# A change to a kernel

A Trainium2 kernel in raw Bass. Each change is traced through the code before it is run; then its result is given, and at the end why.

## The inputs

From the reference program:

~~~python
kernel_name = 'mk_adj_resnorm_d4_adj_r2_9172c1'
~~~

The reference program's inputs, by name, type and shape:

~~~text
x: float32 [4096, 128]
adj: float32 [4096, 4096]
L0_gnn_kernel: float32 [128, 128]
L0_gnn_bias: float32 [128]
L0_gnn_beta: float32 [4096]
L1_gnn_W1: float32 [128, 20]
L1_gnn_b1: float32 [20]
L1_gnn_W2: float32 [20, 20]
L1_gnn_b2: float32 [20]
L1_gnn_W3: float32 [20, 128]
L1_gnn_b3: float32 [128]
L2_gnn_W: float32 [128, 128]
L2_gnn_b: float32 [128]
L3_gnn_W_l: float32 [128, 128]
L3_gnn_W_r: float32 [128, 128]
L3_gnn_W_h: float32 [128, 128]
L3_gnn_W_g: float32 [128, 128]
L3_gnn_gamma: float32 [1]
~~~

## The kernel

This version passes the check below. Parts that the changes do not touch are left out, as marked.

~~~python
from contextlib import ExitStack
import numpy as np
from collections import namedtuple
import concourse.bass as bass
from concourse import mybir
F32 = mybir.dt.float32
F32R = mybir.dt.float32r
ALU = mybir.AluOpType
ACT = mybir.ActivationFunctionType
AX_X = mybir.AxisListType.X
P = 128
N = 4096
D = 128
H = 20
HA = H + 1
NB = N // P
CB = 4
CW = CB * P
NC = NB // CB
GB = 2
NG = NB // GB
TW = GB * CW
NSWEEP = 6
NARROW = (1, 2, 3)
FLAT = (0, 1, 2, 3)
S4, S5 = 4, 5
RAW = 8
HL = 4
XP = 4
EPS = 1e-5
SQRT_GUARD = 1e-8
GQ = N // CW
KP = NB // 2
PW = 2 * CW
NT = GQ * KP
SUB_AT = 18
# ... lines 37 to 43 stand in the diff
    "h1": (1, 2), "dinv0": (0,), "deg": (0,), "inv": (0,), "dg2": (0,), "t1": (0, 3, 4),
    "resid": (0, 3), "b3": (3,), "lb": (3,), "bst": (0, 3, 4), "agg": (0, 3, 4), "var": (0, 3, 4), "std": (0, 3, 4),
    "rc": (0, 3, 4), "rstd": (0, 3, 4), "norm": (0, 3, 4), "xt": (0, 3), "ht": (5,), "uw": (0, 1, 2),
    "vw": (3,), "xfin": (5,), "mm1": range(6), "rr": (0,), "mm2": (1, 2), "tx": (0, 3), "mu": (0, 3),
}
def summed(s):
    return "t1" if s == 4 else "resid"
def done(stage, s, r):
    return r + (1 + NC * sum(q < s for q in STAGES[stage]))
ORDER = (tuple(range(NC)), tuple(reversed(range(NC))), tuple(range(NC)), tuple(reversed(range(NC))))
AHEAD = (1, 2, 2)
LATE = (0, 1, 2, 3)
FILL = {4: (4, 5), 5: (5,)}
KEPT = tuple((c, c + 1) if c + 1 < NC else (c, c - 1) for c in range(NC))
Item = namedtuple("Item", "d h kept fused seq")
def row(s, r):
    return ORDER[s][r] if s in FLAT else r
def joined(s, c, d):
    return s < len(AHEAD) and used(s, c, d) and ORDER[s].index(c) - ORDER[s].index(d) >= AHEAD[s]
# ... lines 63 to 66 left out
def order_of(s, c):
# ... lines 68 to 70 left out
    if s == 0:
# ... lines 72 to 76 left out
        last = [c - 1]
    else:
        last = [d for d in (c + 1, c - 1, c) if d in mine and d in KEPT[c]]
        if s == 1:
            mine.reverse()
    mine = [d for d in mine if d not in last] + last
# ... lines 83 to 120 left out
def sums_through(c, n):
    return sum(len(PLAIN[q]) - 1 for q in range(c)) + max(PLAIN[c].index(n), 1)
def split_no_0(c, n):
    return SPLIT_LIST.index((c, n))
STORES = [(s, r) for s in FLAT for r in range(NC) if any(i.fused for i in ITEMS[s, r])]
def row_end(s, r):
    return [(q, t) for q, t in sorted(ITEMS) if q == 0 or ITEMS[q, t][-1].kept].index((s, r)) + 1
def stored(s, c):
    return STORES.index((s, ORDER[s].index(c))) + 1 if (s, ORDER[s].index(c)) in STORES else 0
def same_bank(s, r):
    return max((n + 1 for n, (q, t) in enumerate(STORES) if (q, t) < (s, r) and t % 2 == r % 2), default=0)
def build(nc, adj_s, x_dram, beta_in, ident_in, comb_in, w, out):
    with ExitStack() as ctx:
        def sb(name, shape, dt=F32, on=ctx):
            return on.enter_context(nc.sbuf_tensor(name, shape, dt))
# ... lines 136 to 141 left out
        w1 = sb("w1", [P, H])
        w2 = sb("w2", [H, H])
        w3 = sb("w3", [P, D])
        w_l2 = sb("w_l2", [P, D])
        w_q, w_k, w_h, w_g = (sb(n, [P, D]) for n in ("w_q", "w_k", "w_h", "w_g"))
        bias0 = sb("bias0", [P, D])
        bias3, bias_l2 = sb("bias3", [P, D]), sb("bias_l2", [P, D])
        b1, b2 = sb("b1", [H, 1]), sb("b2", [H, 1])
        gamma = sb("gamma", [P, 1])
        beta = sb("beta", [P, NB])
        dinv = sb("dinv", [P, NB])
        sq, deg, inv, dg2 = (sb(n, [P, CB]) for n in ("sq", "deg", "inv", "dg2"))
        stats = sb("stats", [P, CB, 6])
        mv = sb("mv", [P, CB, 2])
        ve, std, rstd, nmr = (sb(n, [P, CB]) for n in ("ve", "std", "rstd", "nmr"))
# ... lines 157 to 162 stand in the diff
        v = sb("v", [P, NB * D])
        with ExitStack() as narrow:
            h_a = sb("h_a", [P, NB * HA], F32, narrow)
        o_s = sb("o_s", [P, CW])
        o_s_rest = sb("o_s_rest", [P, NB * HA - CW])
        with ExitStack() as narrow:
            kept_x = sb("kept_x", [P, 4, TW], F32, narrow)
        with ExitStack() as early:
            t0_hi = sb("t0_hi", [P, HL, TW], F32R, early)
        xf = sb("xf", [P, NB * D])
        with ExitStack() as swp:
            with ExitStack() as narrow:
                kept_s = sb("kept_s", [P, 4, TW], F32, narrow)
            st_hi = sb("st_hi", [P, NB * D], F32R, swp)
            with ExitStack() as narrow:
                kept_l = sb("kept_l", [P, 4, TW], F32, narrow)
            st_lo = sb("st_lo", [P, NB * D], F32R, swp)
            raw = sb("raw", [P, RAW, TW], F32, swp)
            with ExitStack() as narrow:
# ... lines 182 to 184 left out
            with ExitStack() as narrow:
                kept_e = sb("kept_e", [P, 4, TW], F32, narrow)
            with ExitStack() as early:
                x_hi = sb("x_hi", [P, NB * D], F32R, early)
            st5_hi = sb("st5_hi", [P, NB * D], F32R, swp)
            with ExitStack() as early:
                x_lo = sb("x_lo", [P, NB * D], F32R, early)
            with ExitStack() as narrow:
                kept_late = sb("kept_late", [P, 4, TW], F32, narrow)
            st5_lo = sb("st5_lo", [P, NB * D], F32R, swp)
            sums = sb("sums", [P, NC, CW], F32, swp)
            at = sb("at", [P, CW], F32, swp)
            xb = sb("xb", [P, CW], F32, swp)
            xt = sb("xt", [P, CW], F32, swp)
            xs = sb("xs", [P, CW], F32, swp)
            bx = sb("bx", [P, CW], F32, swp)
            rsum = sb("rsum", [P, TW], F32, swp)
# ... lines 202 to 210 stand in the diff
                ring = sb("ring", [P, RING, PW], F32, plain)
            ring_lo = sb("ring_lo", [P, RING, PW], F32R, att)
            bt = sb("bt", [P, CW], F32, att)
            q_hi = sb("q_hi", [P, 2, CW], F32R, att)
            q_lo = sb("q_lo", [P, 2, CW], F32R, att)
            k0_hi = sb("k0_hi", [P, CW], F32R, att)
            k0_lo = sb("k0_lo", [P, CW], F32R, att)
            m4, lrec, lg = (sb(n, [P, CB], F32, att) for n in ("m4", "lrec", "lg"))
            stats_a = sb("stats_a", [P, CB, 6], F32, att)
            ve_a, std_a, rstd_a, nmr_a = (sb(n, [P, NB], F32, att) for n in ("ve_a", "std_a", "rstd_a", "nmr_a"))
        h_b = rsum[:, 0:NB * H]
        row_folded = sums[:, 0, :]
        row_picker = comb[:, H:HA]
        w_t = bx
        w_qk, w_hg = k0, w_l2
        acc01 = ctx.enter_context(nc.psum_tensor("acc01", [P, PW], F32))
        acc = [acc01[:, 0:CW], acc01[:, CW:PW]]
        rs01 = ctx.enter_context(nc.psum_tensor("rs01", [P, PW], F32))
        e0, e1 = bank("e0"), bank("e1")
        e23 = ctx.enter_context(nc.psum_tensor("e23", [P, PW], F32))
        e2, e3 = e23[:, 0:CW], e23[:, CW:PW]
        ahead = [rs01[:, 0:CW], rs01[:, CW:PW]]
# ... lines 233 to 237 left out
        const_in, memset_done, out_done = sem("const_in"), sem("memset_done"), sem("out_done")
# ... lines 239 to 249 left out
        (wt_mm, wt_done, wt_mean, wt_scaled, wt_centred, qk_mm, qk_done, q_mm, q_hi_done,
         q_lo_done, k_hi_done, k_lo_done, v1_done, vh_done, vl_done, s_mm, s_copied, s_maxed,
         folded, mt_mm, m4_done, diag_done, row_mm, subbed, exped, ph_done, pl_done, pv_mm,
         bt_done, out_mm, lrec_done, lg_done, o1_done, o2_done, sa_done, mva_done, fin_ve,
         fin_std, fin_rc, fin_nmr, fin_x, fin_xa, l_mm) = (sem(n) for n in (
            "wt_mm wt_done wt_mean wt_scaled wt_centred qk_mm qk_done q_mm q_hi_done "
            "q_lo_done k_hi_done k_lo_done v1_done vh_done vl_done s_mm s_copied s_maxed "
            "folded mt_mm m4_done diag_done row_mm subbed exped ph_done pl_done pv_mm "
            "bt_done out_mm lrec_done lg_done o1_done o2_done sa_done mva_done fin_ve "
            "fin_std fin_rc fin_nmr fin_x fin_xa l_mm").split())
        def cols(t, c, width=CW):
            return t[:, c * width:(c + 1) * width] if isinstance(c, int) else t[:, bass.ds(c * width, width)]
# ... lines 262 to 298 left out
        def wait_slot(sp, s, c, g):
            if s == S4 and first(c) and g < RAW:
                sp.wait_ge(pe_tile, ring_through(T_WIDE - RAW + g))
            else:
                sp.wait_ge(lo_done, lo_no(s, c, g) - (RAW - 1))
        def wait_ring(sp, seq):
# ... lines 305 to 307 left out
            for c in range(NC):
                for n, i in enumerate(ITEMS[0, c]):
                    if i.seq == t:
                        if i.fused:
                            sp.wait_ge(pe_tile, JOINT_AT[c, n])
                            return
                        if (c, n) in SPLIT_LIST:
                            sp.wait_ge(lo_done, split_no_0(c, n) + 1)
                        else:
                            sp.wait_ge(pe_tile, SPLIT_AT[c, n])
                        sp.wait_ge(sum_done, sums_through(c, n))
                        return
            sp.wait_ge(pe_tile, ring_through(t))
# ... lines 321 to 325 left out
        def kept_tile(c, d, h):
            n = 2 * KEPT[c].index(d) + h
# ... lines 328 to 335 left out
                eng.wait_ge(raw_in[i.seq % RAW], 16 * (i.seq // RAW + 1))
            elif s == 0:
                eng.wait_ge(res_in, 64 * (c - len(LATE) + 1))
            elif s == 1 and c in LATE:
                eng.wait_ge(late_in[c], 64)
        def group(t, g):
            return t[:, g * GB * D:(g + 1) * GB * D]
        def block_of(t, b):
            return t[:, b * D:(b + 1) * D]
        def ticks(tick):
            for t in range(NT + LAG):
                tick(t)
        def slot(n):
            return ring[:, n % RING, :]
        def key_block(b):
            if b < CB:
# ... lines 352 to 360 stand in the diff
        TURNED = {r: [q for q in range(NC) if (q + 1 if q > 3 else q + 2) == r] for r in range(NC)}
        S4_PREPARED = {0: 2, 1: 1, 14: 0}
        LN_PARTS = ((0, NB - CB), (NB - CB, NB))
        ACT_FIRST, DVE_FIRST, ACT_SECOND = (0, 6), (6, 20), (20, NB - CB)
        DVE_LAST, ACT_LAST = (NB - CB, NB - 2), (NB - 2, NB)
        RESULT = (ACT_FIRST + ("fin_xa", 1), DVE_FIRST + ("fin_x", 1), ACT_SECOND + ("fin_xa", 2),
                  DVE_LAST + ("fin_x", 2), ACT_LAST + ("fin_xa", 3))
        def score_bank(t):
            return (rs01, e23, acc01)[t % 3] if t < KP - 1 else (e23, rs01)[t % 2]
        def same_bank_earlier(t):
            if t < 3:
                return None
            return t - 3 if t <= KP else t - 2
        def query_bank(i):
            return free_banks[(i - 1) % 2]
# ... lines 376 to 388 left out
        def h_blocks(s, c):
            if s == 2:
                return blocks(cols(h_b, c, CB * H))
            return blocks(cols(h_a, c, CB * HA))[:, :, 0:H]
        def alone(eng):
            eng.sem_inc(past_wait, 1)
        def wait_h(eng, s, d):
            eng.wait_ge(S["uw"], done("uw", s, ORDER[s].index(d)))
        block = ctx.enter_context(nc.Block())
        @block.sync
        def _(sp):
# ... lines 400 to 403 left out
            def load_kept(c):
                if c > len(LATE):
                    sp.wait_ge(res_in, 64 * (c - len(LATE)))
                for d in KEPT[c]:
                    for h in range(2):
                        sp.dma_start(kept_tile(c, d, h), tile(c, 2 * d + h)).then_inc(res_in, 16)
            def load_late():
                sp.wait_ge(pe_acc, NC)
                for c in reversed(LATE):
                    for d in KEPT[c]:
                        for h in range(2):
                            sp.dma_start(kept_tile(c, d, h), tile(c, 2 * d + h)).then_inc(late_in[c], 16)
            def flat(s, r):
# ... lines 417 to 419 left out
                for n, i in enumerate(ITEMS[s, r]):
                    g = 2 * i.d + i.h
                    if s == 0 and c == 0 and n % (NG // XP) == 0:
                        part_no = g * XP // NG
                        sp.dma_start(cols(x, part_no, NB * D // XP),
                                     cols(x_dram, part_no, NB * D // XP)).then_inc(x_in[part_no], 16)
                    if i.kept:
                        continue
                    if i.seq == first_of_1 + RAW:
                        load_late()
                    wait_ring(sp, i.seq)
                    sp.dma_start(raw[:, i.seq % RAW, :], tile(c, g)).then_inc(raw_in[i.seq % RAW], 16)
            first_of_1 = min(i.seq for r in range(NC) for i in ITEMS[1, r] if not i.kept)
            def step(s, c, par):
                if s in FLAT:
                    flat(s, c)
                    return
                for g in range(NG):
                    wait_slot(sp, s, c, g)
                    k = slot_no(s, c, g)
                    sp.dma_start(raw[:, k, :], tile(c, group_no(s, c, g))).then_inc(raw_in[k], 16)
            chunks(sp, step)
            for a, b, by, count in RESULT:
                sp.wait_ge({"fin_x": fin_x, "fin_xa": fin_xa}[by], count)
                sp.dma_start(out[:, a * D:b * D], v[:, a * D:b * D]).then_inc(out_done, 16)
            sp.wait_ge(out_done, 16 * len(RESULT))
        @block.gpsimd
        def _(pool):
            pool.wait_ge(first_in, 16 * len(consts_first))
            pool.wait_ge(x_in[0], 16)
            def keep_old_x(s, c):
                if s == 5:
                    if first(c):
                        pool.wait_ge(S[summed(4)], done(summed(4), 4, NC - 1))
                    else:
                        pool.wait_ge(S["xfin"], done("xfin", 5, c) - 1)
                        pool.wait_ge(S["mm1"], done("mm1", 5, c) - 1)
                    pool.wait_ge(S["norm"], done("norm", 4, NC - 1))
                else:
                    if not (s == 0 and first(c)):
                        pool.wait_ge(S[summed(s)], done(summed(s), s, c) - 1)
                    if s in (3, 4) and first(c):
                        pool.wait_ge(S["norm"], done("norm", {3: 0, 4: 3}[s], NC - 1))
# ... lines 463 to 465 left out
                if s == 0:
                    nc.gpsimd.tensor_tensor(blocks(xb[:, :]), blocks(cols(x, c)), over_blocks(bias0[:, :]),
                                            ALU.add).then_inc(S["xb"], 1)
                else:
                    nc.gpsimd.tensor_copy(xb[:, :], cols(x, row(s, c))).then_inc(S["xb"], 1)
            def first_row(c):
                for n in range(NG):
# ... lines 473 to 477 left out
                    if n == 5:
# ... lines 479 to 481 left out
                        nc.gpsimd.tensor_tensor(blocks(bx[:, :]), blocks(cols(x, c)), spread(cols(beta, c, CB)),
                                                ALU.mult).then_inc(S["bx"], 1)
            def step(s, c, par):
                if s == 0:
                    first_row(c)
                    return
                ps, pc = before(s, c)
                if ps in STAGES["xb"]:
                    keep_old_x(ps, pc)
            chunks(pool, step)
            keep_old_x(5, NC - 1)
            def add_one(j):
                part = cols(x, j, 2 * CW)
                nc.gpsimd.tensor_tensor(blocks(part, NC), blocks(part, NC),
                                        ones_f[:, :].unsqueeze(1).broadcast_to([P, NC, D]),
                                        ALU.add).then_inc(v1_done, 1)
# ... lines 498 to 511 stand in the diff
            def stationary_hi(d):
                act.wait_ge(S["vw"], done("vw", 3, ORDER[3].index(d)))
                nc.scalar.activation(cols(st_hi, d), cols(v, d), ACT.Copy).then_inc(st_hi_done, 1)
            def stationary5_hi(d):
                act.wait_ge(S["norm"], done("norm", 4, d))
                nc.scalar.activation(cols(st5_hi, d), cols(x, d), ACT.Copy).then_inc(st5_hi_done, 1)
            def evacuate(s, c, par):
                if s in NARROW:
                    return
                if s == 0:
                    act.wait_ge(pe_acc, c + 1)
                else:
                    act.wait_ge(pe_tile, tile_no(s, c, NG - 1) + 1)
                if not (s == 0 and first(c)):
                    act.wait_ge(S["mm1"], done("mm1", s, c) - 1)
                nc.scalar.activation(at[:, :], acc[par][:, :], ACT.Copy).then_inc(S["at"], 1)
            def store_ahead(s, r):
# ... lines 529 to 533 left out
                nc.scalar.activation(sums[:, row(s, r), :], ahead[r % 2], ACT.Copy).then_inc(sums_done, 1)
            def second(s, c):
# ... lines 536 to 542 left out
                elif s == 5:
                    act.wait_ge(S["mm1"], done("mm1", s, c))
                    nc.scalar.activation(cols(v, c), e2[:, :], ACT.Copy).then_inc(S["ht"], 1)
# ... lines 546 to 549 left out
            def normalise(s, c):
                if s in STAGES["norm"]:
                    act.wait_ge(S["rstd"], done("rstd", s, c))
                    here = cols(x, row(s, c))
                    for b in range(CB):
                        i = nc.scalar.activation(block_of(here, b), block_of(xs, b), ACT.Identity,
                                                 bias=nmr[:, b:b + 1], scale=rstd[:, b:b + 1])
                    i.then_inc(S["norm"], 1)
            def transposed(s, c):
                if s in STAGES["xt"]:
# ... lines 560 to 562 left out
                    nc.scalar.activation(xt[:, :], e2[:, :], ACT.Copy).then_inc(S["xt"], 1)
            def next_h(s, c):
                if s in STAGES["uw"]:
# ... lines 566 to 569 left out
                    nc.scalar.activation(h_blocks(s + 1, row(s, c)), blocks(e3[:, 0:CB * H]),
                                         ACT.Copy).then_inc(S["uw"], 1)
            def operand_hi(part):
                act.wait_ge(x_in[part], 16)
                nc.scalar.activation(cols(x_hi, part, NB * D // XP), cols(x, part, NB * D // XP),
                                     ACT.Copy).then_inc(x_hi_done, 1)
            def first_row(c):
                for n, i in enumerate(ITEMS[0, c]):
                    if c == 0 and n % (NG // XP) == 0:
                        operand_hi(n * XP // NG)
                    if n in SPLIT_0[c]:
# ... lines 581 to 584 left out
                        nc.scalar.activation(t0_hi[:, u % HL, :], tile_of(0, c, i), ACT.Copy).then_inc(hi_done, 1)
# ... lines 586 to 627 left out
            def step(s, c, par):
# ... lines 629 to 635 left out
                for g in range(NG):
# ... lines 637 to 646 left out
                    nc.scalar.activation(t_hi[:, g % HL, :], raw[:, k, :], ACT.Copy).then_inc(hi_done, 1)
# ... lines 648 to 659 left out
                if s == 5 and first(c):
                    act.wait_ge(wt_mm, 1)
                    nc.scalar.activation(w_t[:, 0:3 * D], e1[:, 0:3 * D], ACT.Copy).then_inc(wt_done, 1)
                if s == 5 and isinstance(c, int) and c == 1:
                    act.wait_ge(qk_mm, 1)
                    nc.scalar.activation(w_qk[:, :], e1[:, 0:D], ACT.Copy)
                    nc.scalar.activation(w_hg[:, :], e1[:, D:2 * D], ACT.Copy).then_inc(qk_done, 1)
                    nc.scalar.activation(k0_hi[:, :], cols(v, 0), ACT.Copy).then_inc(k_hi_done, 1)
                    query_hi(0)
            def keys_hi(c):
                act.wait_ge(S["ht"], done("ht", 5, c))
                nc.scalar.activation(cols(k_hi, c - 1), cols(v, c), ACT.Copy).then_inc(k_hi_done, 1)
            def query_hi(i):
                act.wait_ge(q_mm, i + 1)
                nc.scalar.activation(q_hi[:, i % 2, :], query_bank(i)[:, :], ACT.Copy).then_inc(q_hi_done, 1)
            for dst, src in consts_first:
                nc.scalar.dma_start(dst[:, :], src).then_inc(first_in, 16)
            chunks(act, step)
            evacuate(5, NC - 1, 1)
            def values_hi(j):
                k = SPLIT[j]
                act.wait_ge(v1_done, 2 * k * D // (2 * CW) + 1)
                nc.scalar.activation(v_hi[:, j, :], x[:, 2 * k * D:2 * (k + 1) * D], ACT.Copy).then_inc(vh_done, 1)
# ... lines 683 to 694 stand in the diff
                    act.wait_ge(pv_mm, t - RING + 1)
                nc.scalar.activation(slot(t), score_bank(t)[:, :], ACT.Copy).then_inc(s_copied, 1)
            def evacuate_weighted(i):
                act.wait_ge(pv_mm, (i + 1) * KP)
                if i > 0:
                    act.wait_ge(out_mm, i)
                nc.scalar.activation(bt[:, :], acc[i % 2][:, :], ACT.Copy).then_inc(bt_done, 1)
            def last_deviation(part):
                a, b = LN_PARTS[part]
                act.wait_ge(fin_ve, part + 1)
                nc.scalar.activation(std_a[:, a:b], ve_a[:, a:b], ACT.Sqrt).then_inc(fin_std, 1)
            def last_norm(part, a, b):
                act.wait_ge(fin_nmr, part + 1)
                for n in range(a, b):
                    i = nc.scalar.activation(block_of(v, n), block_of(xf, n), ACT.Identity,
                                             bias=nmr_a[:, n:n + 1], scale=rstd_a[:, n:n + 1])
                i.then_inc(fin_xa, 1)
            def tick(t):
                i, after = ends(t)
                if 0 <= t - EXP_AT < NT:
                    exponent(t - EXP_AT)
                if t < NT:
                    copy_scores(t)
                if t == 0:
                    second(5, NC - 1)
                if t == 2:
                    keys_hi(NC - 1)
                if i is not None and after == 1:
                    evacuate_weighted(i)
                if t < NT - KP and t % KP == KP - 6:
                    query_hi(t // KP + 1)
                if 11 <= t < 11 + NSPLIT:
                    values_hi(t - 11)
# ... lines 728 to 730 left out
            evacuate_weighted(GQ - 1)
# ... lines 732 to 735 left out
        def _(dve):
# ... lines 737 to 759 left out
            def operand_lo(part):
                dve.wait_ge(x_hi_done, part + 1)
                nc.vector.tensor_tensor(cols(x_lo, part, NB * D // XP), cols(x, part, NB * D // XP),
                                        cols(x_hi, part, NB * D // XP).bitcast(F32), ALU.subtract).then_inc(x_lo_done, 1)
# ... lines 764 to 768 left out
            def first_row(c):
                for n in range(NG):
# ... lines 771 to 774 left out
                    if n in PLAIN[c][1:]:
                        row_sum(c, PLAIN[c].index(n))
# ... lines 777 to 787 left out
            def stationary_lo(d):
                dve.wait_ge(st_hi_done, ORDER[3].index(d) + 1)
                nc.vector.tensor_tensor(cols(st_lo, d), cols(v, d), cols(st_hi, d).bitcast(F32),
                                        ALU.subtract).then_inc(st_lo_done, 1)
            def stationary5_lo(d):
                dve.wait_ge(st5_hi_done, d + 1)
                nc.vector.tensor_tensor(cols(st5_lo, d), cols(x, d), cols(st5_hi, d).bitcast(F32),
# ... lines 795 to 809 left out
            def degrees(s, c):
# ... lines 811 to 813 left out
                nc.vector.tensor_tensor(deg[:, :], e1[:, 0:CB], cols(beta, c, CB), ALU.add).then_inc(S["deg"], 1)
# ... lines 815 to 818 left out
                nc.vector.reciprocal(cols(dinv, c, CB), dg2[:, :]).then_inc(S["dinv0"], 1)
            def residual_1(s, c):
                if s in STAGES["t1"]:
# ... lines 822 to 836 left out
                    else:
                        dve.wait_ge(S["xb"], done("xb", s, c))
                        scale = cols(dinv, c, CB)
                        for b in range(CB):
                            i = nc.vector.scalar_tensor_tensor(
                                out=block_of(xs, b), in0=block_of(e0, b), scalar=scale[:, b:b + 1],
                                in1=block_of(xb, b), op0=ALU.mult, op1=ALU.add)
                        i.then_inc(S["t1"], 1)
            def residual_2(s, c):
# ... lines 846 to 853 left out
                elif s == 5:
                    dve.wait_ge(S["mm1"], done("mm1", s, c))
                    dve.wait_ge(S["xb"], done("xb", s, c))
                    nc.vector.tensor_tensor(cols(xf, c), e0[:, :], xb[:, :], ALU.add).then_inc(S["xfin"], 1)
            def statistics(s, c):
                if s in STAGES["bst"]:
                    dve.wait_ge(S[summed(s)], done(summed(s), s, c))
                    for b in range(CB):
                        i = nc.vector.bn_stats(stats[:, b, :], block_of(xs, b))
# ... lines 863 to 877 left out
            def laplacian_h(r):
                dve.wait_ge(S["mu"], done("mu", 3, r))
                c = row(3, r)
                here = blocks(cols(v, c))
                nc.vector.tensor_tensor(here, blocks(e3[:, :]), over_blocks(bias_l2[:, :]), ALU.add).then_inc(S["lb"], 1)
                dve.wait_ge(S["lb"], done("lb", 3, r))
                nc.vector.tensor_tensor(here, here, spread(cols(dinv, c, CB)), ALU.mult).then_inc(S["vw"], 1)
# ... lines 885 to 907 left out
            def step(s, c, par):
# ... lines 909 to 943 left out
                if s == 5 and isinstance(c, int) and c == 1:
                    dve.wait_ge(k_hi_done, 1)
                    nc.vector.tensor_tensor(k0_lo[:, :], cols(v, 0), k0_hi[:, :].bitcast(F32),
                                            ALU.subtract).then_inc(k_lo_done, 1)
                    query_lo(0)
            def keys_lo(c):
                dve.wait_ge(k_hi_done, c + 1)
                nc.vector.tensor_tensor(cols(k_lo, c - 1), cols(v, c), cols(k_hi, c - 1).bitcast(F32),
                                        ALU.subtract).then_inc(k_lo_done, 1)
            def centre_weights():
                dve.wait_ge(wt_done, 1)
                nc.vector.reduce_sum(w_mean[:, :], w_t[:, 2 * D:3 * D], AX_X).then_inc(wt_mean, 1)
                dve.wait_ge(wt_mean, 1)
                nc.vector.tensor_scalar(w_mean[:, :], w_mean[:, :], 1.0 / D, None, ALU.mult).then_inc(wt_scaled, 1)
                dve.wait_ge(wt_scaled, 1)
                nc.vector.tensor_tensor(w_t[:, 2 * D:3 * D], w_t[:, 2 * D:3 * D],
                                        w_mean[:, 0:1].broadcast_to([P, D]), ALU.subtract).then_inc(wt_centred, 1)
            def query_lo(i):
                dve.wait_ge(q_hi_done, i + 1)
                nc.vector.tensor_tensor(q_lo[:, i % 2, :], query_bank(i)[:, :], q_hi[:, i % 2, :].bitcast(F32),
                                        ALU.subtract).then_inc(q_lo_done, 1)
            chunks(dve, step)
# ... lines 966 to 972 stand in the diff
                dve.wait_ge(s_copied, t + 1)
                if k == 0:
                    dve.wait_ge(folded, i)
                    nc.vector.tensor_copy(peak[:, :], score_bank(t)[:, :]).then_inc(s_maxed, 1)
                else:
                    dve.wait_ge(s_maxed, t)
                    nc.vector.tensor_tensor(peak[:, :], score_bank(t)[:, :], peak[:, :], ALU.max).then_inc(s_maxed, 1)
                if k == KP - 1:
                    dve.wait_ge(s_maxed, t + 1)
                    if i > 0:
                        dve.wait_ge(mt_mm, i)
                    nc.vector.tensor_tensor(folded_peak[:, :], peak[:, 0:CW], peak[:, CW:PW],
                                            ALU.max).then_inc(folded, 1)
            def diagonal(i):
                dve.wait_ge(mt_mm, i + 1)
# ... lines 988 to 990 left out
            def subtract(n):
                i, k = divmod(n, KP)
# ... lines 993 to 995 left out
                part = blocks(slot(n), 2)
# ... lines 997 to 1002 left out
            def finish_add(i):
# ... lines 1004 to 1008 left out
                nc.vector.tensor_tensor(cols(xf, i), o_s[:, :], cols(xf, i), ALU.add).then_inc(o2_done, 1)
            def finish_stats(i):
                dve.wait_ge(o2_done, i + 1)
                for b in range(CB):
                    n = nc.vector.bn_stats(stats_a[:, b, :], block_of(xf, i * CB + b))
# ... lines 1014 to 1016 left out
                    k = 2 * (i * CB + b)
                    n = nc.vector.bn_aggr(mv_all[:, k:k + 2], stats_a[:, b, :])
                n.then_inc(mva_done, 1)
            mva = mv_all[:, :].rearrange("p (b t) -> p b t", t=2)
            def last_variance(part):
                a, b = LN_PARTS[part]
                dve.wait_ge(mva_done, b // CB)
                nc.vector.tensor_scalar(ve_a[:, a:b], mva[:, a:b, 1], EPS, None, ALU.add).then_inc(fin_ve, 1)
            def last_scales(part):
                a, b = LN_PARTS[part]
                dve.wait_ge(fin_std, part + 1)
                nc.vector.reciprocal(rstd_a[:, a:b], std_a[:, a:b]).then_inc(fin_rc, 1)
                dve.wait_ge(fin_rc, part + 1)
                nc.vector.scalar_tensor_tensor(out=nmr_a[:, a:b], in0=mva[:, a:b, 0], scalar=-1.0,
                                               in1=rstd_a[:, a:b], op0=ALU.mult, op1=ALU.mult).then_inc(fin_nmr, 1)
                dve.wait_ge(fin_nmr, part + 1)
            def last_norm(a, b):
                for n in range(a, b):
                    i = nc.vector.tensor_scalar(block_of(v, n), block_of(xf, n), rstd_a[:, n:n + 1],
                                                nmr_a[:, n:n + 1], ALU.mult, ALU.add)
                i.then_inc(fin_x, 1)
            def tick(t):
# ... lines 1039 to 1048 stand in the diff
                    keys_lo(NC - 1)
                if t < NT - KP and t % KP == KP - 6:
                    query_lo(t // KP + 1)
                if 12 <= t < 12 + NSPLIT:
                    values_lo(t - 12)
                later = 7 if i == GQ - 2 else 0
                if i is not None and after == 2 + later:
                    finish_sums(i)
                if i is not None and after == 3 + later:
                    finish_add(i)
                if i is not None and after == 4 + later:
                    finish_stats(i)
            ticks(tick)
            last_variance(0)
            last_scales(0)
            last_norm(*DVE_FIRST)
            finish_sums(GQ - 1)
            finish_add(GQ - 1)
            finish_stats(GQ - 1)
# ... lines 1068 to 1071 left out
        def _(pe):
            pe.wait_ge(memset_done, 4)
            mm = nc.tensor.matmul
            def epilogue_1(s, c, par):
                pe.wait_ge(S["at"], done("at", s, c))
                if s == 0:
# ... lines 1078 to 1080 left out
                    for b in range(CB):
                        mm(e0[:, b * D:(b + 1) * D], block_of(at, b), k0[:, :], start=True, stop=True)
                    if stored(0, c):
                        pe.wait_ge(sums_done, stored(0, c))
                    for b in range(CB):
                        i = mm(e1[:, b:b + 1], block_of(row_folded, b), ones_f[:, 0:1], start=True,
                               stop=not stored(0, c))
                        if stored(0, c):
                            i = mm(e1[:, b:b + 1], block_of(sums[:, c, :], b), row_picker, start=False, stop=True)
                elif s in (1, 2):
                    i = mm(e2[:, :], comb[:, :], at[:, :], start=True, stop=True)
                elif s == 3:
                    for b in range(CB):
                        i = mm(block_of(e0, b), block_of(at, b), w3[:, :], start=True, stop=True)
                else:
# ... lines 1096 to 1101 left out
                    for b in range(CB):
                        i = mm(e0[:, b * D:(b + 1) * D], block_of(at, b), ident[:, :], is_transpose=True,
                               start=True, stop=True)
                    if s == 5:
# ... lines 1106 to 1108 left out
                        for b in range(CB):
                            i = mm(e2[:, b * D:(b + 1) * D], block_of(xb, b), ident[:, :], is_transpose=True,
                                   start=True, stop=True)
                i.then_inc(S["mm1"], 1)
            def epilogue_2(s, c):
                if s in (1, 2):
                    pe.wait_ge(S["h1"], done("h1", s, c))
                    pe.wait_ge(S["uw"], done("uw", s, c) - 1)
                    for b in range(CB):
                        i = mm(e3[:, b * H:(b + 1) * H], xt[0:H, b * P:(b + 1) * P],
                               w2[:, :] if s == 1 else ident[0:H, 0:H], start=True, stop=True)
                    i.then_inc(S["mm2"], 1)
            def epilogue_3(s, c):
                if s in (0, 3):
                    pe.wait_ge(S["norm"], done("norm", s, c))
                    here = cols(x, row(s, c))
                    for b in range(CB):
                        i = mm(e2[:, b * D:(b + 1) * D], block_of(here, b), ident[:, :], is_transpose=True,
                               start=True, stop=True)
                    i.then_inc(S["tx"], 1)
            def epilogue_4(s, c):
                if s in (0, 3):
# ... lines 1131 to 1139 left out
                    for b in range(CB):
                        i = mm(e3[:, b * wide:(b + 1) * wide], block_of(xt, b), rhs[:, :], start=True, stop=True)
                    i.then_inc(S["mu"], 1)
            def turn_weights():
                for n, t in enumerate((w_q, w_k, w_h)):
                    i = mm(block_of(e1, n), t[:, :], ident[:, :], is_transpose=True, start=True, stop=True)
                i.then_inc(wt_mm, 1)
            def fold_weights():
                pe.wait_ge(wt_centred, 1)
                mm(block_of(e1, 0), block_of(w_t, 0), block_of(w_t, 1), start=True, stop=True)
                mm(block_of(e1, 1), block_of(w_t, 2), w_g[:, :], start=True, stop=True).then_inc(qk_mm, 1)
            def query(i):
# ... lines 1152 to 1158 left out
                mm(query_bank(i)[:, :], w_qk[:, :], cols(v, i), start=True, stop=True).then_inc(q_mm, 1)
            def first_sweep(c, par):
# ... lines 1161 to 1165 left out
                for n, i in enumerate(items):
# ... lines 1167 to 1169 left out
                    if n in SPLIT_0[c]:
# ... lines 1171 to 1175 left out
                        for b, m in blocks_of:
                            mm(a[:, :], block_of(x_hi, b), hi[:, m], start=(n == 0 and m.start == 0), stop=False)
                            mm(a[:, :], block_of(x_lo, b), hi[:, m], start=False, stop=False)
                        pe.wait_ge(lo_done, u + 1)
                        for b, m in blocks_of:
                            k = mm(a[:, :], block_of(x_hi, b), lo[:, m], start=False, stop=False)
                    else:
                        wait_tile(pe, 0, c, i)
                        for b, m in blocks_of:
                            k = mm(a[:, :], block_of(x, b), tile_of(0, c, i)[:, m],
                                   start=(n == 0 and m.start == 0), stop=False)
                    k.then_inc(pe_tile, 1)
                    if i.fused and i.h == 1:
# ... lines 1189 to 1191 left out
                        for b in range(CB):
                            t = tile_of(0, c, items[n - 1 + b // GB])
                            k = mm(f[32 * b:32 * b + HA, :], cols(h_a, i.d * CB + b, HA),
# ... lines 1195 to 1207 left out
                for n in range(CB):
                    m = mm(block_of(a, n), block_of(bx, n), ident[:, :], start=False, stop=(n == CB - 1))
                m.then_inc(pe_acc, 1)
            def fill(n):
# ... lines 1212 to 1217 left out
                for d in FILL[c]:
                    wait_h(pe, 0, d)
                    for b in range(CB):
                        t = kept_tile(c, d, b // GB)
                        m = mm(o[32 * b:32 * b + H, :], h_block(1, d * CB + b),
# ... lines 1223 to 1251 left out
            def products(s, r, n):
# ... lines 1253 to 1263 left out
                for j in range(GB):
                    b, k = i.d * CB + i.h * GB + j, 32 * (2 * i.h + j)
                    m = mm(a[k:k + H, :], h_block(s, b), t[:, j * CW:(j + 1) * CW],
                           start=(i.d == items[0].d), stop=(i.d == items[-1].d))
                if i.fused:
                    for j in range(GB):
                        b, k = i.d * CB + i.h * GB + j, 32 * (2 * (1 - i.h) + j)
                        m = mm(f[k:k + H, :], h_block(s + 1, b), t[:, j * CW:(j + 1) * CW],
# ... lines 1272 to 1306 left out
            def wide_sweep(s, c, par):
# ... lines 1308 to 1312 left out
                for g in range(NG):
                    k, gg = g % HL, group_no(s, c, g)
                    hi, lo = t_hi[:, k, :], t_lo[:, k, :]
                    if first(c) and g % 2 == 0:
                        if s == S4:
                            pe.wait_ge(st_lo_done, ORDER[3].index(gg // 2) + 1)
# ... lines 1319 to 1321 left out
                    for j in range(GB):
                        b, m = gg * GB + j, slice(j * CW, (j + 1) * CW)
                        mm(a[:, :], block_of(st_h, b), hi[:, m], start=(g == 0 and j == 0), stop=False)
                        mm(a[:, :], block_of(st_l, b), hi[:, m], start=False, stop=False)
                    pe.wait_ge(lo_done, lo_no(s, c, g) + 1)
                    for j in range(GB):
                        b, m = gg * GB + j, slice(j * CW, (j + 1) * CW)
                        i = mm(a[:, :], block_of(st_h, b), lo[:, m], start=False,
# ... lines 1330 to 1345 left out
            def scores(t):
                i, k = divmod(t, KP)
# ... lines 1348 to 1359 left out
                for u in range(2):
                    o = score_bank(t)[:, u * CW:(u + 1) * CW]
                    kh, kl = key_block(2 * k + u)
                    mm(o, kh, qh, start=True, stop=False)
                    mm(o, kh, ql, start=False, stop=False)
                    n = mm(o, kl, qh, start=False, stop=True)
                n.then_inc(s_mm, 1)
            def transpose_peak(i):
                pe.wait_ge(folded, i + 1)
                for b in range(CB):
                    n = mm(block_of(free_banks[i % 2], b), block_of(folded_peak, b), ident[:, :],
                           is_transpose=True, start=True, stop=True)
                n.then_inc(mt_mm, 1)
            def peak_row(i):
                pe.wait_ge(m4_done, i + 1)
                for b in range(CB):
                    n = mm(block_of(free_banks[i % 2], b), m4[:, b:b + 1].broadcast_to([P, P]), ident[:, :],
                           is_transpose=True, start=True, stop=True)
                n.then_inc(row_mm, 1)
            def weighted(n):
                i, k = divmod(n, KP)
                pe.wait_ge(exped, n + 1)
                if i == 0 and k % 4 == 0:
                    pe.wait_ge(v1_done, k // 4 + 1)
# ... lines 1384 to 1398 stand in the diff
                               start=False, stop=(k == KP - 1 and u == 1))
                    r.then_inc(pv_mm, 1)
                    return
                for u in range(2):
                    b = 2 * k + u
                    r = mm(o, block_of(x, b), slot(n)[:, u * CW:(u + 1) * CW], start=(b == 0), stop=(b == NB - 1))
                r.then_inc(pv_mm, 1)
            def out_proj(i):
                pe.wait_ge(bt_done, i + 1)
                for b in range(CB):
                    n = mm(acc[i % 2][:, b:b + 1], block_of(bt, b), ones_d[:, 0:1], start=True, stop=True)
                n.then_inc(l_mm, 1)
                for b in range(CB):
                    n = mm(block_of(free_banks[i % 2], b), block_of(bt, b), w_hg[:, :], start=True, stop=True)
                n.then_inc(out_mm, 1)
            def tick(t):
                i, after = ends(t)
                if t < NT:
# ... lines 1417 to 1428 stand in the diff
                    query(t // KP + 1)
            ticks(tick)
            out_proj(GQ - 1)
INPUTS = ["beta", "L0_gnn_kernel", "L0_gnn_bias", "L1_gnn_W1", "L1_gnn_b1", "L1_gnn_W2", "L1_gnn_b2", "L1_gnn_b3",
          "L2_gnn_W", "L2_gnn_b", "L3_gnn_W_l", "L3_gnn_W_r", "L3_gnn_W_h", "L3_gnn_W_g",
          "L3_gnn_gamma"]
def kernel(**inputs):
    import concourse.bacc as bacc
    from concourse.bass_utils import run_bass_kernel_spmd
    nc = bacc.Bacc("TRN2", target_bir_lowering=False, num_devices=1, dynamic_dma_scratch_size=4096)
    adj = np.asarray(inputs["adj"]).reshape(P, NC, CB, P, NG, GB).transpose(1, 4, 3, 5, 2, 0)
    arrays = {
        "adj_s": np.ascontiguousarray(adj).reshape(NC * NG, P, TW),
        "x": np.ascontiguousarray(inputs["x"]).reshape(P, NB * D),
        "beta": np.ascontiguousarray(inputs["L0_gnn_beta"]).reshape(P, NB),
# ... lines 1444 to 1453 left out
    out = nc.dram_tensor("out", (P, NB * D), F32, kind="ExternalOutput").ap()
# ... lines 1455 to 1457 left out
~~~

## The check

Each version is built for the chip and then run in the instruction-level simulator with its race detector on. The run must end, and the outputs must be finite and agree with the reference within bounds. A version can fail by a data race, a semaphore race, a deadlock, NaN or inf, wrong values, a read of memory that it has not written, or a refusal by the build. The simulator fills memory that was never written with NaN and refuses most reads of bytes that still belong to an earlier tile.

## Change 1, to the kernel above

~~~diff
--- before.py
+++ after.py
@@ -37,7 +37,10 @@
 EXP_AT = 19
 LAG = 21
 RING = 22
-SPLIT = tuple(range(1, KP, 2))
+SPLIT = tuple(k for k in range(KP) if k % 4)
+HALF = tuple(range(1, KP, 2))
+SPLIT_PAIRS = [n for n in range(NT) if n % KP in (SPLIT if n // KP < GQ - 2 else HALF)]
+NPH = 3
 NSPLIT = len(SPLIT)
 STAGES = {
     "xb": (0, 3, 4, 5), "bx": (0,), "at": range(6), "sq": (0,),
@@ -157,6 +160,8 @@
         mv_all = sb("mv_all", [P, NB * 2])
         w_mean = sb("w_mean", [P, 1])
         ones_d = sb("ones_d", [P, 1])
+        with ExitStack() as last:
+            x_lo_v = sb("x_lo_v", [P, NB * D], F32R, last)
         x = sb("x", [P, NB * D])
         with ExitStack() as narrow:
             kept_v = sb("kept_v", [P, 4, TW], F32, narrow)
@@ -202,9 +207,8 @@
         with ExitStack() as att:
             k_hi = sb("k_hi", [P, N - CW], F32R, att)
             k_lo = sb("k_lo", [P, N - CW], F32R, att)
-            p_hi = sb("p_hi", [P, 2, PW], F32R, att)
+            p_hi = sb("p_hi", [P, NPH, PW], F32R, att)
             v_hi = sb("v_hi", [P, NSPLIT, 2 * D], F32R, att)
-            v_lo = sb("v_lo", [P, NSPLIT, 2 * D], F32R, att)
             peak = sb("peak", [P, PW], F32, att)
             folded_peak = sb("folded_peak", [P, CW], F32, att)
             with ExitStack() as plain:
@@ -352,9 +356,7 @@
                 return block_of(k0_hi, b), block_of(k0_lo, b)
             return block_of(k_hi, b - CB), block_of(k_lo, b - CB)
         def split_no(n):
-            return n // KP * NSPLIT + SPLIT.index(n % KP)
-        def split_pair(m):
-            return m // NSPLIT * KP + SPLIT[m % NSPLIT]
+            return SPLIT_PAIRS.index(n)
         def ends(t):
             i, r = divmod(t - (KP - 1) - LAG, KP)
             return i if 0 <= i < GQ else None, r
@@ -498,14 +500,14 @@
             def weights_lo(n):
                 m = split_no(n)
                 pool.wait_ge(ph_done, m + 1)
-                nc.gpsimd.tensor_tensor(ring_lo[:, n % RING, :], slot(n), p_hi[:, m % 2, :].bitcast(F32),
+                nc.gpsimd.tensor_tensor(ring_lo[:, n % RING, :], slot(n), p_hi[:, m % NPH, :].bitcast(F32),
                                         ALU.subtract).then_inc(pl_done, 1)
             pool.wait_ge(pe_tile, tile_no(S5, NC - 1, NG - 1) + 1)
             pool.wait_ge(S["xb"], done("xb", 5, NC - 1))
             for j in range(NC // 2):
                 add_one(j)
             for n in range(NT):
-                if n % KP in SPLIT:
+                if n in SPLIT_PAIRS:
                     weights_lo(n)
         @block.scalar
         def _(act):
@@ -683,12 +685,12 @@
             def exponent(n):
                 act.wait_ge(subbed, n + 1)
                 nc.scalar.activation(slot(n), slot(n), ACT.Exp).then_inc(exped, 1)
-                if n % KP in SPLIT:
+                if n in SPLIT_PAIRS:
                     m = split_no(n)
                     act.wait_ge(exped, n + 1)
-                    if m > 1:
-                        act.wait_ge(pv_mm, split_pair(m - 2) + 1)
-                    nc.scalar.activation(p_hi[:, m % 2, :], slot(n), ACT.Copy).then_inc(ph_done, 1)
+                    if m >= NPH:
+                        act.wait_ge(pv_mm, SPLIT_PAIRS[m - NPH] + 1)
+                    nc.scalar.activation(p_hi[:, m % NPH, :], slot(n), ACT.Copy).then_inc(ph_done, 1)
             def copy_scores(t):
                 act.wait_ge(s_mm, t + 1)
                 if t >= RING:
@@ -966,7 +968,7 @@
             def values_lo(j):
                 k = SPLIT[j]
                 dve.wait_ge(vh_done, j + 1)
-                nc.vector.tensor_tensor(v_lo[:, j, :], x[:, 2 * k * D:2 * (k + 1) * D],
+                nc.vector.tensor_tensor(cols(x_lo_v, k, 2 * D), x[:, 2 * k * D:2 * (k + 1) * D],
                                         v_hi[:, j, :].bitcast(F32), ALU.subtract).then_inc(vl_done, 1)
             def maximum(t):
                 i, k = divmod(t, KP)
@@ -1039,10 +1041,10 @@
                 i, after = ends(t)
                 if 0 <= t - SUB_AT < NT:
                     subtract(t - SUB_AT)
+                if t < NT:
+                    maximum(t)
                 if t % KP == 0 and 0 < t <= NT:
                     diagonal(t // KP - 1)
-                if t < NT:
-                    maximum(t)
                 if t == 1:
                     residual_2(5, NC - 1)
                 if t == 4:
@@ -1384,15 +1386,15 @@
                 if k == 0 and i > 1:
                     pe.wait_ge(lrec_done, i - 1)
                 o = acc[i % 2][:, :]
-                if k in SPLIT:
+                if n in SPLIT_PAIRS:
                     j, m = SPLIT.index(k), split_no(n)
                     if i == 0:
                         pe.wait_ge(vl_done, j + 1)
                     pe.wait_ge(ph_done, m + 1)
                     for u in range(2):
-                        vh, ph = block_of(v_hi[:, j, :], u), p_hi[:, m % 2, u * CW:(u + 1) * CW]
+                        vh, ph = block_of(v_hi[:, j, :], u), p_hi[:, m % NPH, u * CW:(u + 1) * CW]
                         mm(o, vh, ph, start=(k == 0 and u == 0), stop=False)
-                        mm(o, block_of(v_lo[:, j, :], u), ph, start=False, stop=False)
+                        mm(o, block_of(x_lo_v, 2 * k + u), ph, start=False, stop=False)
                     pe.wait_ge(pl_done, m + 1)
                     for u in range(2):
                         r = mm(o, block_of(v_hi[:, j, :], u), ring_lo[:, n % RING, u * CW:(u + 1) * CW],
@@ -1417,12 +1419,12 @@
                     scores(t)
                 if t == 0:
                     epilogue_1(5, NC - 1, 1)
+                if 0 <= t - LAG < NT:
+                    weighted(t - LAG)
                 if t % KP == 0 and 0 < t <= NT:
                     transpose_peak(t // KP - 1)
                 if t % KP == 1 and 1 < t <= NT + 1:
                     peak_row(t // KP - 1)
-                if 0 <= t - LAG < NT:
-                    weighted(t - LAG)
                 if i is not None and after == 2:
                     out_proj(i)
                 if t < NT - KP and t % KP == KP - 6:
~~~

### Trace

**Step 1, the hunks.**
- Constants: `SPLIT` becomes the k with `k % 4`. New are `HALF` (odd k), `SPLIT_PAIRS` over n, and `NPH = 3`. `NSPLIT` follows `SPLIT`.
- Allocation: `x_lo_v`, [P, NB*D] F32R, sits inside `with ExitStack() as last:` directly before `x`.
- `p_hi` goes from 2 to `NPH` slots; `v_lo` is removed; `v_hi` grows with `NSPLIT`.
- `split_no` is an index into `SPLIT_PAIRS`; `split_pair` is gone.
- Pool `weights_lo`: `m % NPH`, called for `n in SPLIT_PAIRS`.
- Scalar `exponent`: same test, with the reuse wait on `pv_mm` taken from `m - NPH`.
- DVE `values_lo` writes `x_lo_v` instead of `v_lo`.
- DVE tick: `maximum` moves before `diagonal`.
- PE `weighted`: the branch tests `SPLIT_PAIRS`, and the low values come from `x_lo_v`.
- PE tick: `weighted` moves before `transpose_peak` and `peak_row`.

**Step 2, constants by hand.** NB=32, KP=16, GQ=8, NT=128. `SPLIT` = 1,2,3,5,6,7,9,10,11,13,14,15, so NSPLIT=12. `HALF` = 1,3,5,...,15, eight values. For i=0..5 (n < 96) `SPLIT_PAIRS` takes 12 per query chunk, 72 in all. For i=6,7 it takes 8 each, 16 in all, total 88. `HALF` is a subset of `SPLIT`, so `SPLIT.index(k)` in `weighted` always finds its entry.

**Step 3, space.** `p_hi` was 2*1024*4 = 8192 bytes and is now 12288. `v_hi` was 8*256*4 = 8192 and is now 12288. `v_lo` gave back 8192. The net change in `att` is 0 bytes. `x_lo_v` is released at the end of its `with`, before `x` is allocated, so it adds nothing.

**Step 4, where does x_lo_v lie?** A tensor entered on a stack that closes at once leaves its bytes to the next allocation. The printed pairs show that use: `kept_v` (4*1024*4 = 16384 bytes) before `v` (16384 bytes), and `h_a` before `o_s` and `o_s_rest`, whose widths sum to NB*HA. `x_lo_v` is 32*128*4 = 16384 bytes, exactly the size of `x`. So `x_lo_v` and `x` are the same bytes, block for block.

**Step 5, the in-place write.** `values_lo(j)` with k = SPLIT[j] computes `cols(x_lo_v, k, 2 * D)` from `x[:, 2*k*D:2*(k+1)*D]` minus `v_hi[:, j, :]`. Source and destination start at the same address with unit step. `tensor_tensor` on fp32 runs at 1x with both sources in SBUF, so each element is read before its own place is written. The Scalar reader of those bytes, `values_hi(j)`, is closed by `dve.wait_ge(vh_done, j + 1)`. `values_hi` itself waits for `v1_done`: for k=15, 2*15*128//1024+1 = 4, the final `add_one`. The Pool writer is therefore ordered too.

**Step 6, who reads x blocks afterwards?** After j=0..11 every pair in `SPLIT` holds (x+1) minus its rounded high part, a small remainder. Pairs 0,4,8,12 keep the full x+1. In `weighted` for i=0, k=1, n=1 is in `SPLIT_PAIRS`: the PE waits `vl_done >= 1`, multiplies `v_hi` and `block_of(x_lo_v, 2)`, and is right. For k=0 the plain path reads blocks 0 and 1 of `x`, untouched, and is right. A middle trip, i=3, k=2, n=50: in `SPLIT_PAIRS`, right.

**Step 7, the chunks that use HALF.** Take i=6, k=2, n=98. n // KP = 6, which is not below GQ-2 = 6, so `HALF` decides, and 2 is not in it. `if n in SPLIT_PAIRS` is false, so control reaches `r = mm(o, block_of(x, b), slot(n)[...], start=(b == 0), stop=(b == NB - 1))` with b=4,5. Does `x` still hold the values there? No: `values_lo(1)` (k=2) ran at DVE tick 13 and replaced those bytes by the remainder. `v_hi` is not used on this path. The same holds for k=6,10,14, in i=6 and again in i=7. No printed line restores these blocks.

**Step 8, size of the error.** For query chunks 6 and 7, 4 of 16 key pairs (8 of 32 blocks) contribute nearly nothing. `out_proj` derives the denominator from the same `bt` through `ones_d`, so both numerator and denominator lose those keys: a softmax over three quarters of the keys. A query whose weight lies in a dropped block gets quite another vector. All of it is finite. The accesses are ordered: the PE already waited `vl_done` up to 12 during i=0, so no race is reported here. The bytes were written, so they are not NaN.

**Step 9, p_hi reuse.** For m=3 (n=5) Scalar waits for `pv_mm` of SPLIT_PAIRS[0]+1 = 2. That matmul waits `pl_done`, so the Pool read is over as well. Progress: inside full chunks the distance n - SPLIT_PAIRS[m-3] is 4. `weighted(n-4)` stands at PE tick n+17, and the exponent at Scalar tick n+19. At the boundary n=97 looks back to 93, distance 4. In `HALF`, n=101 looks back to 97 at the boundary, and later ones to n-6. No cycle appears.

**Step 10, the DVE swap.** At t=16 `maximum(16)` waits `s_copied >= 17`, which needs `scores(16)`, issued on the PE before `transpose_peak(0)`. At t=32 Scalar first does `exponent(13)`, needing `subbed >= 14` from DVE tick 31. `maximum` at k=0 waits `folded` and writes only `peak`; `folded_peak` is written at k=15 behind `mt_mm`. This closes.

**Step 11, the PE swap.** At t=32 `weighted(11)` needs `exped >= 12` (Scalar tick 30), which needs `subbed` from DVE tick 29. None of these waits on `transpose_peak(1)`. At t=33 `weighted(12)` precedes `peak_row(1)` likewise. Lines 1348 to 1359 and most of lines 988 to 1002 are left out, and no order is claimed from the lines left out.

**Step 12, ring_lo and vl timing.** Pool writes ring_lo for n after `ph_done`, hence after `copy_scores(n)` waited `pv_mm >= n - RING + 1`, so the old slot is consumed. `values_lo(11)` is at DVE tick 23, and `weighted(15)` at PE tick 36.

**Step 13, weighing.** Space, order and progress hold on the printed lines. The certain fault is step 7: the plain path in chunks 6 and 7 reads `x` at k=2,6,10,14 after it was overwritten through `x_lo_v`. The read is of written, ordered, finite bytes, so the forecast is a mismatch with the reference in the last two query chunks. A lesser possibility is that the simulator objects to reading those bytes under the name `x`.

Verdict before the run: it gives wrong values (chance of passing: 8 in 100).

### Result

The version read memory that it had not written, or went out of bounds.

~~~text
RuntimeError: Attempt to read data for sbuf tensor x (id: 40) accessed memory that's potentially conflicting with
  - x_lo_v (line 138, 
~~~

## Trying a fix

Step 7 found it: the refused `x` (id 40) read fits `block_of(x, b)` for k=2, 6, 10, 14 in chunks 6 and 7, whose bytes `x_lo_v` now owns. The message is cut after `line 138`. These pairs must take both value halves against the unsplit weights.

~~~diff
--- before.py
+++ after.py
@@ -1404,5 +1404,11 @@
                 for u in range(2):
                     b = 2 * k + u
-                    r = mm(o, block_of(x, b), slot(n)[:, u * CW:(u + 1) * CW], start=(b == 0), stop=(b == NB - 1))
+                    weights = slot(n)[:, u * CW:(u + 1) * CW]
+                    if k in SPLIT:
+                        vh = block_of(v_hi[:, SPLIT.index(k), :], u).bitcast(F32)
+                        mm(o, vh, weights, start=False, stop=False)
+                        r = mm(o, block_of(x_lo_v, b).bitcast(F32), weights, start=False, stop=False)
+                    else:
+                        r = mm(o, block_of(x, b), weights, start=(b == 0), stop=(b == NB - 1))
                 r.then_inc(pv_mm, 1)
             def out_proj(i):
~~~

Full weights multiply `v_hi` plus `x_lo_v`, restoring the value sum; only untouched pairs 0, 4, 8, 12 read `x`. The i=0 `vl_done` waits cover both halves, and space and `pv_mm` counts stay. Pair 0 still starts the bank and pair 15 stops it. Risks are the F32 views in the matmul and an ownership check coarser than single blocks, which would also refuse the untouched pairs. Chance of passing: 77 in 100.

The patched version passed the check.

The run confirms that the simulator accepts the F32 views and that its ownership check lets `block_of(x, b)` pass for pairs 0, 4, 8 and 12; it was not run on a chip. The patch cures the fault. It gives up the single matmul per block on eight pair visits, for 16 extra matmuls. "must take both value halves" is too strong: a low-value buffer apart from `x` would leave these blocks whole too, if SBUF has room for it, which the printed lines do not show.

## Why change 1 failed

The rule is the check's own: most reads of bytes that still belong to an earlier tile are refused. The message names no instruction, so n = 98, blocks 4 and 5, is the likely first read.

Before the change the low parts went to `v_lo`, apart from `x`, and one `SPLIT` served every chunk.

By the code a chip would multiply remainders in place of values and return wrong numbers without an error (not run).

The trace in hindsight. Step 7 found the fault. The miss is in steps 8 and 13. Step 8 says "The bytes were written, so they are not NaN" and passes on to wrong values. Step 13 ranks an objection to reading the bytes "under the name `x`" as the lesser possibility. Step 8 weighs only the rule for unwritten bytes, while the check's text also refuses bytes that belong to an earlier tile. The refusal comes at the read, before any comparison.

Step 9 has a wrong number. The three split pairs before n = 101 are 99, 97 and 95, so it looks back to 95, a distance of 6, and it is n = 103 that looks back to 97. The lookback at n = 99 is 94, a distance of 5. Its conclusion stands, since every distance is at least 4, and the patched version passed with these waits unchanged.

To carry over. When a remainder overwrites its source through an aliased name, list every later branch that still reads the source for each index, in chunks that use a smaller split set too. Where the check tracks the owner of bytes, expect it to refuse the read before values are compared.
